# A change to a kernel

A Trainium2 kernel in raw Bass. Each change is traced through the code before it is run; then its result is given, and at the end why.

## The inputs

From the reference program:

~~~python
kernel_name = 'mk_decoder_preln_d1_seqx_r8_2d640b'
~~~

The reference program's inputs, by name, type and shape:

~~~text
x: float32 [8, 128, 512]
ctx_4096: float32 [8, 128, 512]
L0_attn_w_q: float32 [512, 4096]
L0_attn_w_k: float32 [512, 1024]
L0_attn_w_v: float32 [512, 1024]
L0_attn_w_o: float32 [4096, 512]
L0_ffn_gate_qweight: int32 [64, 1376]
L0_ffn_gate_scales: float16 [4, 1376]
L0_ffn_gate_zeros: int32 [4, 172]
L0_ffn_up_qweight: int32 [64, 1376]
L0_ffn_up_scales: float16 [4, 1376]
L0_ffn_up_zeros: int32 [4, 172]
L0_ffn_down_qweight: int32 [172, 512]
L0_ffn_down_scales: float16 [11, 512]
L0_ffn_down_zeros: int32 [11, 64]
~~~

## The kernel

This version passes the check below. Parts that the changes do not touch are left out, as marked.

~~~python
from contextlib import ExitStack
import concourse.bass as bass
from concourse import mybir
ALU = mybir.AluOpType
ACT = mybir.ActivationFunctionType
AX_X = mybir.AxisListType.X
F32 = mybir.dt.float32
# ... lines 8 to 13 stand in the diff
NIBBLES = 8
PRIME = 2
def decoder_kernel(nc, x, ctx_in, w_q, w_k, w_v, w_o,
                   gate_q, gate_s, gate_z, up_q, up_s, up_z, down_q, down_s, down_z, out):
    NB, S, H = x.shape
    T = NB * S
    HC = H // P
    NG = w_k.shape[1] // P
    HG = w_q.shape[1] // w_k.shape[1]
    HALF = 512
    NH = T // HALF
    BH = HALF // S
    INTER = gate_q.shape[1]
    NT = (INTER + P - 1) // P
    SCALE = float(P) ** -0.5
    assert S == P and H == HALF and NH == 2 and HG == 4 and NG % 2 == 0
    HBLK = ["k", "v"] + [f"q{j}" for j in range(HG)]
    BLOCKS = [(u, 1) for u in HBLK] + [(u, 0) for u in HBLK]
    NBLK = len(BLOCKS)
    FILL = {0: [0, 1], 1: [2, 3], 2: [4], 3: [5], 4: [6], 5: [7], 6: [8], 7: [9], 8: [10], 9: [11]}
    TURN_V = {1: 1, 6: 0}
    CTX_FILL = {t: (2 * (t - 2), 2 * (t - 2) + 1) for t in range(2, 2 + NB // 2)}
    SLOTS = NB + 2
    AT_NORM2, AT_SIM, AT_NORM3 = 3, 4, 6
# ... lines 38 to 44 stand in the diff
    FIRST_UNITS = len(HBLK)
    UNITS = len(HBLK) + HG
    with ExitStack() as stack:
        def sem(name):
            return stack.enter_context(nc.semaphore(name))
        def allocator(scope):
            return lambda name, shape, dt=F32: scope.enter_context(nc.sbuf_tensor(name, shape, dt))
        sb = allocator(stack)
        xacc = sb("xacc", [P, NB, H])
        xn = sb("xn", [P, 2, H])
        ident = sb("ident", [P, P])
        causal = sb("causal", [P, P])
        stats = sb("stats", [P, NB, 6])
        meanvar = sb("meanvar", [P, NB, 2])
# ... lines 59 to 71 stand in the diff
        negmax = sb("negmax", [P, 2, HG])
        rowsum = sb("rowsum", [P, 2, HG])
        rowinv = sb("rowinv", [P, 2, HG])
        xmax = sb("xmax", [P, 2])
        xneg = sb("xneg", [P, 2])
        xsum = sb("xsum", [P, 2])
        xinv = sb("xinv", [P, 2])
# ... lines 79 to 84 stand in the diff
        CTX_BANK = [BK_XS] * 4 + [BK_FT] * 4
        def gate_up_bank(r, m, h):
            return 4 * r + 2 * m + h
        with ExitStack() as scope:
            sb = allocator(scope)
            xt_hi = sb("xt_hi", [P, HC, T], F32R)
            xt_lo = sb("xt_lo", [P, HC, T], F32R)
            wq_hi = sb("wq_hi", [P, HG, HC, P], F32R)
            wq_lo = sb("wq_lo", [P, HG, HC, P], F32R)
            wk_hi = sb("wk_hi", [P, HC, P], F32R)
            wk_lo = sb("wk_lo", [P, HC, P], F32R)
            wv_hi = sb("wv_hi", [P, HC, P], F32R)
            wv_lo = sb("wv_lo", [P, HC, P], F32R)
            wq_raw = sb("wq_raw", [P, HC, HG * P])
            wk_raw = sb("wk_raw", [P, HC, P])
            wv_raw = sb("wv_raw", [P, HC, P])
            wo_raw = sb("wo_raw", [P, HG, H])
            wo_hi = sb("wo_hi", [P, HG, H], F32R)
            wo_lo = sb("wo_lo", [P, HG, H], F32R)
            qt = sb("qt", [P, HG, T])
            kt = sb("kt", [P, T])
            vt = sb("vt", [P, HALF])
            v_hi = sb("v_hi", [P, NB, P], F32R)
            v_lo = sb("v_lo", [P, NB, P], F32R)
            probs = sb("probs", [P, 2, HG, P])
            pt_hi = sb("pt_hi", [P, HG, P], F32R)
# ... lines 111 to 117 stand in the diff
            ft_lo = sb("ft_lo", [P, HC, T], F32R)
            f_hi = sb("f_hi", [P, 2, 2, HC, P], F32R)
            f_lo = sb("f_lo", [P, 2, 2, HC, P], F32R)
            with ExitStack() as cross_scope:
                sb = allocator(cross_scope)
# ... lines 123 to 132 stand in the diff
        ld_w = {k: sem(f"ld_w{k}") for k in "qkvo"}
        ld_cx = sem("ld_cx")
        consts_pool = sem("consts_pool")
        consts_dve = sem("consts_dve")
        stat_step = sem("stat_step")
        var_ready = [sem(f"var_ready{i}") for i in range(3)]
        rstd_step = sem("rstd_step")
        rstd_ready = [sem(f"rstd_ready{i}") for i in range(3)]
        ln_ready = [sem(f"ln_ready{i}") for i in range(3)]
        ln_turned = [sem(f"ln_turned{i}") for i in range(3)]
        ln_hi = [sem(f"ln_hi{i}") for i in range(3)]
        ln_lo = [sem(f"ln_lo{i}") for i in range(3)]
        w_hi = sem("w_hi")
        w_lo = sem("w_lo")
        proj_done = sem("proj_done")
        proj_out = sem("proj_out")
        vt_done = sem("vt_done")
        vt_hi = sem("vt_hi")
        vt_lo = sem("vt_lo")
        score_done = sem("score_done")
# ... lines 153 to 155 left out
        exp_done = sem("exp_done")
        inv_ready = sem("inv_ready")
        prob_ready = sem("prob_ready")
        pt_done = sem("pt_done")
        pthi_ready = sem("pthi_ready")
        ptlo_ready = sem("ptlo_ready")
        pv_done = sem("pv_done")
        athi_ready = sem("athi_ready")
        atlo_ready = sem("atlo_ready")
        o_done = sem("o_done")
        o_added = sem("o_added")
        cx_turned = sem("cx_turned")
        cx_out = sem("cx_out")
        xs_done = sem("xs_done")
        xs_max = sem("xs_max")
        xs_neg = sem("xs_neg")
        xs_exp = sem("xs_exp")
        xs_inv = sem("xs_inv")
        xs_prob = sem("xs_prob")
# ... lines 175 to 182 stand in the diff
        gu_done = sem("gu_done")
        sig_ready = sem("sig_ready")
        gs_ready = sem("gs_ready")
        int_ready = sem("int_ready")
        inthi_ready = sem("inthi_ready")
        intlo_ready = sem("intlo_ready")
        down_done = sem("down_done")
        y16_ready = sem("y16_ready")
        y_ready = sem("y_ready")
        stored = sem("stored")
        FIRST_BLOCKS = len(HBLK)
# ... lines 194 to 199 stand in the diff
            if raw:
                return {"k": lambda: wk_raw[:], "v": lambda: wv_raw[:],
                        "q": lambda: wq_raw[:, :, j * P:(j + 1) * P], "o": lambda: wo_raw[:, j]}[kind]()
            return {"k": lambda: (wk_hi[:], wk_lo[:]), "v": lambda: (wv_hi[:], wv_lo[:]),
                    "q": lambda: (wq_hi[:, j], wq_lo[:, j]), "o": lambda: (wo_hi[:, j], wo_lo[:, j])}[kind]()
        def width(n):
            return min(P, INTER - n * P)
        block = stack.enter_context(nc.Block())
        @block.sync
        def _(sp):
            wq_v = w_q.rearrange("(c p) n -> p c n", p=P)
            wk_v = w_k.rearrange("(c p) n -> p c n", p=P)
            wv_v = w_v.rearrange("(c p) n -> p c n", p=P)
            wo_v = w_o.rearrange("(h p) n -> p h n", p=P)
            def load_w(kind, g):
                dst, src = {
                    "q": (wq_raw, lambda: wq_v[:, :, g * HG * P:(g + 1) * HG * P]),
                    "k": (wk_raw, lambda: wk_v[:, :, g * P:(g + 1) * P]),
                    "v": (wv_raw, lambda: wv_v[:, :, g * P:(g + 1) * P]),
# ... lines 219 to 246 stand in the diff
                    load_w("k", 0)
# ... lines 248 to 256 stand in the diff
                    sp.wait_ge(w_lo, before + 1)
                    load_w("k", g + 1)
                    sp.wait_ge(w_lo, before + 2)
                    load_w("v", g + 1)
                    sp.wait_ge(w_lo, before + 2 + HG)
# ... lines 262 to 275 stand in the diff
                sp.dma_start(out[b], xacc[:, b, :]).then_inc(stored, 16)
            sp.wait_ge(stored, 16 * NB)
        @block.tensor
        def _(pe):
            for s in (score_done, pt_done, pv_done, o_done, gu_done):
                pe.sem_inc(s, PRIME)
            def passes(dst, a_hi, a_lo, b_hi, b_lo, start, stop):
                pe.matmul(dst, a_hi, b_hi, start=start, stop=False)
                pe.matmul(dst, a_hi, b_lo, start=False, stop=False)
                return pe.matmul(dst, a_lo, b_hi, start=False, stop=stop)
            def turn_tile(bank, src):
                for c in range(HC):
                    mm = pe.transpose(psum[:, bank, c * P:(c + 1) * P], src[:, c * P:(c + 1) * P], ident[:])
                return mm
            def project(unit, n, bank):
                hi, lo = weight(unit)
                cols = slice(n * HALF, (n + 1) * HALF)
                for c in range(HC):
                    mm = passes(psum[:, bank, :], hi[:, c, :], lo[:, c, :], xt_hi[:, c, cols],
# ... lines 295 to 329 left out
            def turn_context(t, k):
                if t in CTX_FILL:
                    b = CTX_FILL[t][k]
                    if b == 0:
                        pe.wait_ge(ld_cx, 16)
                    elif CTX_BANK[b] == CTX_BANK[b - 1]:
# ... lines 336 to 338 left out
                    turn_tile(CTX_BANK[b], cx[:, b, :]).then_inc(cx_turned, 1)
# ... lines 340 to 350 left out
            def turn_queries(t):
                b = t - AT_NORM2
                if 0 <= b < NB:
# ... lines 354 to 356 left out
                    else:
                        pe.wait_ge(vt_lo, NG * NH)
                    turn_tile(BK_XT, xn[:, b % 2, :]).then_inc(ln_turned[1], 1)
            def cross_output(t):
                b = t - AT_SIM
                if 0 <= b < NB:
# ... lines 363 to 367 left out
                    pe.matmul(psum[:, BK_XC, :], xprobs[:, b % 2, :], cx[:, b, :],
                              start=True, stop=True).then_inc(xc_done, 1)
            def turn_third(t):
                b = t - AT_NORM3
                if 0 <= b < NB:
# ... lines 373 to 377 left out
                    turn_tile(BK_FT, xm[:, b % 2, :]).then_inc(ln_turned[2], 1)
            def group(g, more):
                step, blocks = g * NB, g * NBLK + FIRST_BLOCKS
                for t in range(SLOTS):
# ... lines 382 to 396 left out
                    if t in TURN_V and (more or TURN_V[t] == 1):
# ... lines 398 to 402 left out
                    if not more:
                        turn_context(t, 0)
                    for i in FILL[t]:
                        unit, n = BLOCKS[i]
                        if n == 0 and not more:
# ... lines 408 to 412 left out
                    if not more:
                        cross_scores(t)
                        if t >= EARLY:
# ... lines 416 to 424 left out
                    if t >= 2 and (more or t < EARLY):
                        out_heads(g, t - 2)
                    if not more:
# ... lines 428 to 431 left out
            with pe.Fori(0, LAST) as g:
                group(g, True)
            group(LAST, False)
            def gate_up(n, r, w, m, h):
                pe.wait_ge(flo_ready, n * 2 + m + 1)
                for c in range(HC):
                    cols = slice(h * HALF, (h + 1) * HALF)
                    mm = passes(psum[0:w, gate_up_bank(r, m, h), :], f_hi[:, r, m, c, 0:w],
                                f_lo[:, r, m, c, 0:w], ft_hi[:, c, cols], ft_lo[:, c, cols],
# ... lines 441 to 448 left out
            for t in range(SLOTS, ALL_SLOTS):
# ... lines 450 to 454 left out
                if k < EARLY_TILES * 2:
# ... lines 456 to 460 left out
            for n in range(EARLY_TILES):
                for m in range(2):
                    gate_up(n, n, P, m, 1)
            with pe.Fori(0, (NT - 3 - EARLY_TILES) // 2) as pair:
                for r in range(2):
                    inner_tile(pair * 2 + EARLY_TILES + r, r, P)
            for n in range(NT - 3, NT):
                inner_tile(n, n % 2, width(n))
            last_r = (NT - 1) % 2
            free_last = [gate_up_bank(last_r, m, h) for h in range(NH) for m in range(2)]
            free_first = [b for b in range(NB) if b not in free_last]
            for c in range(NT):
                w, r, m = width(c), (NT + c) % 2, (c // 2) % 2
                pe.wait_ge(flo_ready, 2 * NT + c + 1)
                pe.wait_ge(intlo_ready, c + 1 + PRIME)
                for b in free_first + free_last if c == 0 else range(NB):
                    if c == 0 and b == free_first[0]:
                        pe.wait_ge(int_ready, NT - 1 + PRIME)
                    if c == 0 and b == free_last[0]:
                        pe.wait_ge(int_ready, NT + PRIME)
                    mm = passes(psum[:, b, :], int_hi[0:w, c, b * P:(b + 1) * P], int_lo[0:w, c, b * P:(b + 1) * P],
                                f_hi[0:w, r, m].rearrange("p a b -> p (a b)"),
                                f_lo[0:w, r, m].rearrange("p a b -> p (a b)"), c == 0, c == NT - 1)
                    if c == NT - 1:
                        mm.then_inc(down_done, 1)
                if c < NT - 1:
                    mm.then_inc(gu_done, 1)
        @block.scalar
        def _(act):
# ... lines 490 to 495 left out
            def project_out(unit, n, bank):
                cols = slice(n * HALF, (n + 1) * HALF)
                dst = vt[:] if unit == "v" else kt[:, cols] if unit == "k" else qt[:, int(unit[1:]), cols]
                act.copy(dst, psum[:, bank, :]).then_inc(proj_out, 1)
# ... lines 500 to 505 left out
            def normalise(b, k, dst):
# ... lines 507 to 509 left out
                act.activation(dst[:, b % 2, :], xacc[:, b, :], ACT.Identity, bias=shift[:, b:b + 1],
# ... lines 511 to 546 left out
            def third_norm(t):
                b = t - AT_NORM3
                if 0 <= b < NB:
                    normalise(b, 2, xm)
# ... lines 551 to 562 left out
            def early_first(unit):
                act.wait_ge(fw_ready, unit + 1)
                act.wait_ge(proj_done, CTX_BLOCKS)
                act.copy(f_hi[:, unit // 2, unit % 2], f_w[:, unit % 2]).then_inc(fhi_ready, 1)
            def group(g, more):
                step, blocks = g * NB, g * NBLK + FIRST_BLOCKS
                for t in range(SLOTS):
# ... lines 570 to 575 left out
                    if not more:
# ... lines 577 to 584 left out
                    if t in TURN_V and (more or TURN_V[t] == 1):
# ... lines 586 to 589 left out
                    if not more:
                        context_first(t, 0)
                    for i in FILL[t]:
                        unit, n = BLOCKS[i]
                        if n == 0 and not more:
# ... lines 595 to 601 left out
                    if not more:
                        if t >= EARLY:
# ... lines 604 to 610 left out
                    if not more:
                        if t < EARLY:
# ... lines 613 to 618 left out
                    for unit in SPLIT.get(t, ()):
# ... lines 620 to 624 left out
                        elif more:
# ... lines 626 to 628 left out
            with act.Fori(0, LAST) as g:
                group(g, True)
            group(LAST, False)
# ... lines 632 to 638 left out
            def weight_first(unit, r, m, before, w):
                act.wait_ge(fw_ready, unit + 1)
                act.wait_ge(gu_done, before + PRIME)
                act.copy(f_hi[:, r, m, :, 0:w], f_w[:, m, :, 0:w]).then_inc(fhi_ready, 1)
            def tile_weights(n, r, w):
                for m in range(2):
                    weight_first(n * 2 + m, r, m, n * 2 + m - 3, w)
            def down_weights(c):
                w, r, m = width(c), (NT + c) % 2, (c // 2) % 2
                act.wait_ge(fw_ready, 2 * NT + c + 1)
                act.wait_ge(gu_done, (2 * (NT - 2 + c % 2) + m + 1 if c < 4 else 2 * NT + c - 3) + PRIME)
                act.copy(f_hi[0:w, r, m], f_w[0:w, c % 2]).then_inc(fhi_ready, 1)
            def inner(n, r, w):
                act.wait_ge(gu_done, n * 2 + 1 + PRIME)
                act.wait_ge(int_ready, n + PRIME)
                gate = psum[0:w, 4 * r:4 * r + 2, :].rearrange("p a b -> p (a b)")
                act.activation(f_sig[0:w, :], gate, ACT.Sigmoid).then_inc(sig_ready, 1)
            def inner_first(n, w):
                act.wait_ge(int_ready, n + 1 + PRIME)
                act.copy(int_hi[0:w, bass.ds(n, 1), :].rearrange("p a b -> p (a b)"),
                         f_int[0:w, :]).then_inc(inthi_ready, 1)
            inner(0, 0, P)
            tile_weights(2, 0, P)
            inner_first(0, P)
            inner(1, 1, P)
            inner_first(1, P)
            with act.Fori(0, (NT - 3 - EARLY_TILES) // 2) as pair:
                for r in range(2):
                    n = pair * 2 + EARLY_TILES + r
                    inner(n, r, P)
                    tile_weights(n + 1, 1 - r, P)
                    inner_first(n, P)
            for n in range(NT - 3, NT):
                inner(n, n % 2, width(n))
                if n + 1 < NT:
                    tile_weights(n + 1, (n + 1) % 2, width(n + 1))
                else:
                    down_weights(0)
                inner_first(n, width(n))
            for c in range(1, NT):
                down_weights(c)
            for b in range(NB):
# ... lines 681 to 683 left out
                act.copy(y16[:, b % 2, :], psum[:, b, :]).then_inc(y16_ready, 1)
        @block.gpsimd
        def _(pool):
# ... lines 687 to 694 left out
            pool.iota(z_shift[:], pattern=[[4, NIBBLES]], base=0, channel_multiplier=0).then_inc(consts_pool, 1)
# ... lines 696 to 703 left out
            def inverse_deviation(b, k):
                v, r, n = vareps[:, b:b + 1], rstd[:, b:b + 1], newton[:, b:b + 1]
                pool.wait_ge(var_ready[k], b + 1)
                after(pool.tensor_scalar(v, meanvar[:, b, 1:2], EPS, 1.0, ALU.add, ALU.mult))
                after(pool.tensor_tensor(r, v, halfneg[:], ALU.pow))
                after(pool.tensor_tensor(n, r, r, ALU.mult))
                after(pool.tensor_tensor(n, n, v, ALU.mult))
                after(pool.tensor_scalar(n, n, -0.5, 1.5, ALU.mult, ALU.add))
                after(pool.tensor_tensor(r, r, n, ALU.mult))
                pool.tensor_scalar(shift[:, b:b + 1], meanvar[:, b, 0:1], r, -1.0, ALU.mult,
                                   ALU.mult).then_inc(rstd_ready[k], 1)
            def split_second(unit, count):
                hi, lo = weight(unit)
                pool.wait_ge(w_hi, count)
                pool.tensor_tensor(lo, weight(unit, raw=True), hi.bitcast(F32), ALU.subtract).then_inc(w_lo, 1)
# ... lines 719 to 724 left out
            def group(g, more):
                step, n = g * NB, 0
                for t in range(SLOTS):
                    if t < NB:
                        pool.wait_ge(inv_ready, step + t + 1)
                        pool.tensor_tensor(probs[:, t % 2], probs[:, t % 2],
                                           rowinv[:, t % 2, :].unsqueeze(2).to_broadcast([P, HG, P]),
                                           ALU.mult).then_inc(prob_ready, 1)
                    for unit in SPLIT.get(t, ()):
                        if unit[0] == "o" or more:
                            n += 1
                            split_second(unit, g * UNITS + FIRST_UNITS + n)
                    if not more:
                        cross(t)
                        early(t)
            def cross(t):
                b = t - AT_NORM3 + (1 if t <= SLOTS else 2)
                if 0 <= b < NB:
                    inverse_deviation(b, 2)
                b = t - AT_NORM2 + 1
                if 0 <= b < NB:
# ... lines 746 to 755 stand in the diff
                                   f_hi[:, r, m, :, 0:w].bitcast(F32), ALU.subtract).then_inc(flo_ready, 1)
            def early(t):
# ... lines 758 to 768 stand in the diff
            for t in range(SLOTS, ALL_SLOTS):
                cross(t)
# ... lines 771 to 788 stand in the diff
                at = bass.ds(n, 1)
                pool.tensor_tensor(int_lo[0:w, at, :].rearrange("p a b -> p (a b)"), f_int[0:w, :],
                                   int_hi[0:w, at, :].rearrange("p a b -> p (a b)").bitcast(F32),
                                   ALU.subtract).then_inc(intlo_ready, 1)
            tile_weights(2, 0, P)
            inner_second(0, P)
            inner_second(1, P)
            with pool.Fori(0, (NT - 3 - EARLY_TILES) // 2) as pair:
                for r in range(2):
                    n = pair * 2 + EARLY_TILES + r
                    tile_weights(n + 1, 1 - r, P)
                    inner_second(n, P)
            for n in range(NT - 3, NT):
                if n + 1 < NT:
                    tile_weights(n + 1, (n + 1) % 2, width(n + 1))
                else:
                    down_weights(0)
                inner_second(n, width(n))
            for c in range(1, NT):
                down_weights(c)
        @block.vector
        def _(dve):
            for s in (masked, ptlo_ready, atlo_ready, o_added, int_ready):
                dve.sem_inc(s, PRIME)
            steps = [0]
            def after(ins):
                steps[0] += 1
                ins.then_inc(stat_step, 1)
                dve.wait_ge(stat_step, steps[0])
            def count(b, k):
                after(dve.bn_stats(stats[:, b, :], xacc[:, b, :]))
                dve.bn_aggr(meanvar[:, b, :], stats[:, b, :]).then_inc(var_ready[k], 1)
            def tile_second(b, k, hi, lo, bank):
                dve.wait_ge(ln_hi[k], b + 1)
                cols = slice(b * P, (b + 1) * P)
                dve.tensor_tensor(lo[:, :, cols], psum[:, bank, :].rearrange("p (c t) -> p c t", c=HC),
                                  hi[:, :, cols].bitcast(F32), ALU.subtract).then_inc(ln_lo[k], 1)
# ... lines 826 to 832 left out
            dve.tensor_scalar(q_shift[:], part_i[:], NIBBLES - 1, 2, ALU.bitwise_and,
                              ALU.logical_shift_left).then_inc(consts_dve, 1)
            def v_second(n):
                dve.tensor_tensor(v_lo[:, n * BH:(n + 1) * BH, :],
                                  psum[:, BK_VT, :].rearrange("p (a b) -> p a b", a=BH),
                                  v_hi[:, n * BH:(n + 1) * BH, :].bitcast(F32),
                                  ALU.subtract).then_inc(vt_lo, 1)
            dve.wait_ge(vt_hi, 1)
            v_second(0)
            def cross_max(t):
                b = t - AT_SIM
                if 0 <= b < NB:
                    r = slice(b % 2, b % 2 + 1)
                    dve.wait_ge(xs_done, b + 1)
                    dve.tensor_reduce(xmax[:, r], psum[:, BK_XS, 0:P], AX_X, ALU.max).then_inc(xs_max, 1)
                    dve.wait_ge(xs_max, b + 1)
                    dve.tensor_scalar(xneg[:, r], xmax[:, r], -SCALE, None, ALU.mult).then_inc(xs_neg, 1)
            def cross_inverse(t):
                b = t - AT_SIM
                if 0 <= b < NB:
                    r = slice(b % 2, b % 2 + 1)
                    dve.wait_ge(xs_exp, b + 1)
                    dve.reciprocal(xinv[:, r], xsum[:, r]).then_inc(xs_inv, 1)
                    dve.wait_ge(xs_inv, b + 1)
                    dve.tensor_scalar(xprobs[:, b % 2, :], xprobs[:, b % 2, :], xinv[:, r], None,
                                      ALU.mult).then_inc(xs_prob, 1)
            def third_second(t):
                b = t - AT_NORM3
                if 0 <= b < NB:
                    tile_second(b, 2, ft_hi, ft_lo, BK_FT)
            def add_heads(g, u):
# ... lines 864 to 873 stand in the diff
                count(u, 1)
            def cross_last(t):
                b = t - AT_NORM3 + 1
                if 0 <= b < NB:
                    dve.wait_ge(xc_done, b + 1)
                    dve.tensor_tensor(xacc[:, b, :], psum[:, BK_XC, :], xacc[:, b, :],
                                      ALU.add).then_inc(x_added, 1)
                    dve.wait_ge(x_added, b + 1)
                    count(b, 2)
            def group(g, more):
                step = g * NB
                for t in range(SLOTS + 1 if more else SLOTS):
                    if t < NB:
                        r = t % 2
                        dve.wait_ge(score_done, step + t + 1 + PRIME)
                        dve.wait_ge(pt_done, step + t - 1 + PRIME)
                        dve.tensor_tensor(probs[:, r], psum[:, BK_S, :].rearrange("p (a b) -> p a b", a=HG),
                                          causal[:].unsqueeze(1).to_broadcast([P, HG, P]),
                                          ALU.add).then_inc(masked, 1)
# ... lines 893 to 895 left out
                        dve.tensor_scalar(negmax[:, r, :], rowmax[:, r, :], -SCALE, None,
                                          ALU.mult).then_inc(neg_ready, 1)
                    if 1 <= t <= NB:
                        u = t - 1
                        dve.wait_ge(pthi_ready, step + u + 1)
                        dve.tensor_tensor(pt_lo[:], psum[:, BK_T, :].rearrange("p (a b) -> p a b", a=HG),
                                          pt_hi[:].bitcast(F32), ALU.subtract).then_inc(ptlo_ready, 1)
                    if not more:
                        cross_max(t)
                    if t >= 3 and (more or t < EARLY):
                        add_heads(g, t - 3)
                    if t < NB:
                        dve.wait_ge(exp_done, step + t + 1)
                        dve.reciprocal(rowinv[:, t % 2, :], rowsum[:, t % 2, :]).then_inc(inv_ready, 1)
                    if not more:
                        cross_inverse(t)
                        if t > AT_SIM:
                            cross_last(t)
                        if t == EARLY - 1:
                            dve.wait_ge(o_added, step + t - 2 + PRIME)
                            count(t - 3, 1)
                        if t >= EARLY:
                            add_and_count(g, t - 2)
# ... lines 919 to 926 stand in the diff
                        dve.tensor_tensor(at_lo[:, u % 2], psum[:, BK_PV, :].rearrange("p (a b) -> p a b", a=HG),
                                          at_hi[:, u % 2].bitcast(F32), ALU.subtract).then_inc(atlo_ready, 1)
                    if not more:
# ... lines 930 to 969 stand in the diff
            for t in range(SLOTS, ALL_SLOTS):
                cross_max(t)
                cross_inverse(t)
                if t == SLOTS:
# ... lines 974 to 989 stand in the diff
                dve.wait_ge(sig_ready, n + 1)
                dve.tensor_tensor(f_sig[0:w, :], gate, f_sig[0:w, :], ALU.mult).then_inc(gs_ready, 1)
                dve.wait_ge(gs_ready, n + 1)
# ... lines 993 to 1013 stand in the diff
                dve.tensor_tensor(xacc[:, b, :], xacc[:, b, :], y16[:, b % 2, :], ALU.add).then_inc(y_ready, 1)
_INS = ["x", "ctx_4096", "L0_attn_w_q", "L0_attn_w_k", "L0_attn_w_v", "L0_attn_w_o",
        "L0_ffn_gate_qweight", "L0_ffn_gate_scales", "L0_ffn_gate_zeros",
        "L0_ffn_up_qweight", "L0_ffn_up_scales", "L0_ffn_up_zeros",
        "L0_ffn_down_qweight", "L0_ffn_down_scales", "L0_ffn_down_zeros"]
def kernel(**inputs):
    import numpy as np
    import concourse.bacc as bacc
    from concourse.bass_utils import run_bass_kernel_spmd
    nc = bacc.Bacc("TRN2", target_bir_lowering=False, num_devices=1)
    arrays, args = {}, []
    for name in _INS:
        a = np.ascontiguousarray(inputs[name])
        arrays[f"in_{name}"] = a
        args.append(nc.dram_tensor(f"in_{name}", a.shape, mybir.dt.from_np(a.dtype), kind="ExternalInput").ap())
    shape = inputs["x"].shape
    args.append(nc.dram_tensor("out_0", shape, F32, kind="ExternalOutput").ap())
    decoder_kernel(nc, *args)
    got = run_bass_kernel_spmd(nc, [arrays], core_ids=[0])
    return got.results[0]["out_0"]
~~~

## The check

Each version is built for the chip and then run in the instruction-level simulator with its race detector on. The run must end, and the outputs must be finite and agree with the reference within bounds. A version can fail by a data race, a semaphore race, a deadlock, NaN or inf, wrong values, a read of memory that it has not written, or a refusal by the build. The simulator fills memory that was never written with NaN and refuses most reads of bytes that still belong to an earlier tile.

## Change 1, to the kernel above

~~~diff
--- before.py
+++ after.py
@@ -8,6 +8,7 @@
 F32R = mybir.dt.float32r
 F16 = mybir.dt.float16
 I32 = mybir.dt.int32
+I8 = mybir.dt.int8
 P = 128
 EPS = 1e-5
 MASKED = -1e30
@@ -38,7 +39,10 @@
     ALL_SLOTS = NB + AT_NORM3
     EARLY = 4
     EARLY_TILES = 2
-    EARLY_UNPACK = {0: 0, 1: 1, 8: 2, 9: 3}
+    STRIPS = 2 * HC + (NT + 1) // 2
+    STEPS = 4
+    STRIP_LOADS = 16 * 4
+    assert STRIPS == 2 * (NG - 1) and 2 * H <= INTER and INTER % (2 * NIBBLES) == 0
     EARLY_SCALE = {1: 0, 2: 1, 8: 2, 9: 3}
     EARLY_SECOND = {4: 0, 5: 1, 9: 2, 10: 3}
     SPLIT = {0: ["o0", "o1"], 1: ["o2", "o3"], 2: ["k"], 3: ["v"], 4: ["q0"], 5: ["q1"], 6: ["q2"], 7: ["q3"]}
@@ -59,13 +63,9 @@
         vareps = sb("vareps", [P, NB])
         shift = sb("shift", [P, NB])
         halfneg = sb("halfneg", [P, 1])
-        xm = sb("xm", [P, 2, H])
-        f_q = sb("f_q", [P, 2, 2, HC, P], I32)
-        f_z = sb("f_z", [P, 2, 2, HC, P // NIBBLES], I32)
         f_s = sb("f_s", [P, 2, 2, HC, P], F16)
-        f_zn = sb("f_zn", [P, HC, P], I32)
-        f_m = sb("f_m", [P, 2, HC, P])
         f_w = sb("f_w", [P, 2, HC, P])
+        m8 = sb("m8", [P, STRIPS, INTER], I8)
         rstd = sb("rstd", [P, NB])
         newton = sb("newton", [P, NB])
         rowmax = sb("rowmax", [P, 2, HG])
@@ -79,6 +79,19 @@
         part_i = sb("part_i", [P, 1], I32)
         q_shift = sb("q_shift", [P, 1], I32)
         z_shift = sb("z_shift", [P, NIBBLES], I32)
+        with ExitStack() as scope:
+            sb = allocator(scope)
+            u_q = sb("u_q", [P, 2, INTER], I32)
+            u_zn = sb("u_zn", [P, INTER], I32)
+            u_z = sb("u_z", [P, 2, INTER // NIBBLES], I32)
+        with ExitStack() as scope:
+            sb = allocator(scope)
+            f_sig = sb("f_sig", [P, T])
+            f_int = sb("f_int", [P, T])
+            y16 = sb("y16", [P, 2, H], F16)
+        sb = allocator(stack)
+        cx = sb("cx", [P, NB, H])
+        sb("behind_cx", [P, 3 * INTER + 2 * INTER // NIBBLES - NB * H], I32)
         psum = stack.enter_context(nc.psum_tensor("psum", [P, 8, HALF], F32))
         BK_S, BK_T, BK_PV, BK_O, BK_VT, BK_PROJ = 0, 2, 4, 6, 1, (3, 5)
         BK_XT, BK_XS, BK_XC, BK_FT = BK_VT, 7, 3, 5
@@ -111,7 +124,6 @@
             pt_lo = sb("pt_lo", [P, HG, P], F32R)
             at_hi = sb("at_hi", [P, 2, HG, P], F32R)
             at_lo = sb("at_lo", [P, 2, HG, P], F32R)
-            cx = sb("cx", [P, NB, H])
         with ExitStack() as scope:
             sb = allocator(scope)
             ft_hi = sb("ft_hi", [P, HC, T], F32R)
@@ -123,10 +135,8 @@
                 cxt = sb("cxt", [P, HC, T])
                 query_t = sb("query_t", [P, 2, HC, P])
                 xprobs = sb("xprobs", [P, 2, P])
+                xm = sb("xm", [P, 2, H])
             sb = allocator(scope)
-            f_sig = sb("f_sig", [P, T])
-            f_int = sb("f_int", [P, T])
-            y16 = sb("y16", [P, 2, H], F16)
             int_hi = sb("int_hi", [P, NT, T], F32R)
             int_lo = sb("int_lo", [P, NT, T], F32R)
         ld_x = [sem(f"ld_x{b}") for b in range(NB)]
@@ -175,8 +185,8 @@
         xc_done = sem("xc_done")
         x_added = sem("x_added")
         ld_f = [sem(f"ld_f{i}") for i in range(2)]
-        fq_step = sem("fq_step")
-        fm_ready = sem("fm_ready")
+        ld_u = [sem(f"ld_u{i}") for i in range(2)]
+        unpacked = sem("unpacked")
         fw_ready = sem("fw_ready")
         fhi_ready = sem("fhi_ready")
         flo_ready = sem("flo_ready")
@@ -194,6 +204,8 @@
         CTX_BLOCKS = NG * NBLK
         LAST = NG - 1
         ATT = NG * NB
+        TILE_LOADS = 16 * 2
+        DOWN_LOADS = 16
         TILES = NB
         def weight(unit, raw=False):
             kind, j = unit[0], int(unit[1:] or 0)
@@ -219,28 +231,38 @@
                     "o": (wo_raw, lambda: wo_v[:, g * HG:(g + 1) * HG, :]),
                 }[kind]
                 sp.dma_start(dst[:], src()).then_inc(ld_w[kind], 16)
-            def load_ffn(n):
+            def load_strip(i):
+                r = i % 2
+                if i < 2 * HC:
+                    m, c = divmod(i, HC)
+                    q, z = ((gate_q, gate_z), (up_q, up_z))[m]
+                    halves = [(q[c * P // NIBBLES:(c + 1) * P // NIBBLES], z[c:c + 1], P, k * INTER // 2, k * INTER // 2,
+                               INTER // 2) for k in range(2)]
+                elif 2 * (i - 2 * HC) + 1 < NT:
+                    c0 = 2 * (i - 2 * HC)
+                    halves = [(down_q[c * P // NIBBLES:(c + 1) * P // NIBBLES], down_z[c:c + 1], P, 0, (c - c0) * H, H)
+                              for c in (c0, c0 + 1)]
+                else:
+                    w = width(NT - 1)
+                    c = NT - 1
+                    halves = [(down_q[c * P // NIBBLES:(c * P + w) // NIBBLES], down_z[c:c + 1], w, k * H // 2, k * H // 2,
+                               H // 2) for k in range(2)]
+                for q, z, rows, at, to, n in halves:
+                    sp.dma_start(u_q[0:rows, r, to:to + n],
+                                 q[:, at:at + n].unsqueeze(1).to_broadcast([rows // NIBBLES, NIBBLES, n])
+                                 ).then_inc(ld_u[r], 16)
+                    sp.dma_start(u_z[0:rows, r, to // NIBBLES:(to + n) // NIBBLES],
+                                 z[:, at // NIBBLES:(at + n) // NIBBLES].to_broadcast([rows, n // NIBBLES])
+                                 ).then_inc(ld_u[r], 16)
+            def load_scales(n):
                 r, c0, w = n % 2, n * P, width(n)
-                for m, (q, s, z) in enumerate(((gate_q, gate_s, gate_z), (up_q, up_s, up_z))):
-                    for c in range(HC):
-                        rows = q[c * P // NIBBLES:(c + 1) * P // NIBBLES, c0:c0 + w]
-                        sp.dma_start(f_q[:, r, m, c, 0:w],
-                                     rows.unsqueeze(1).to_broadcast([P // NIBBLES, NIBBLES, w])
-                                     ).then_inc(ld_f[r], 16)
+                for m, s in enumerate((gate_s, up_s)):
                     sp.dma_start(f_s[:, r, m, :, 0:w],
                                  s[:, c0:c0 + w].unsqueeze(0).to_broadcast([P, HC, w])).then_inc(ld_f[r], 16)
-                    zc, zw = c0 // NIBBLES, w // NIBBLES
-                    sp.dma_start(f_z[:, r, m, :, 0:zw],
-                                 z[:, zc:zc + zw].unsqueeze(0).to_broadcast([P, HC, zw])).then_inc(ld_f[r], 16)
             def load_down(c):
                 r, w = (NT + c) % 2, width(c)
-                rows = down_q[c * P // NIBBLES:(c * P + w) // NIBBLES, :]
-                sp.dma_start(f_q[0:w, r, 0].rearrange("p a b -> p (a b)"),
-                             rows.unsqueeze(1).to_broadcast([w // NIBBLES, NIBBLES, H])).then_inc(ld_f[r], 16)
                 sp.dma_start(f_s[0:w, r, 0].rearrange("p a b -> p (a b)"),
                              down_s[c:c + 1, :].to_broadcast([w, H])).then_inc(ld_f[r], 16)
-                sp.dma_start(f_z[0:w, r, 0].rearrange("p a b -> p (a b)"),
-                             down_z[c:c + 1, :].to_broadcast([w, H // NIBBLES])).then_inc(ld_f[r], 16)
             for b in range(NB):
                 sp.dma_start(xacc[:, b, :], x[b]).then_inc(ld_x[b], 16)
                 if b == BH - 1:
@@ -248,9 +270,10 @@
                     load_w("v", 0)
                     load_w("q", 0)
             load_w("o", 0)
-            load_ffn(0)
-            load_ffn(1)
-            sp.dma_start(cx[:], ctx_in.rearrange("b c s -> c b s")).then_inc(ld_cx, 16)
+            load_strip(0)
+            load_strip(1)
+            load_scales(0)
+            load_scales(1)
             for g in range(NG):
                 before = g * UNITS + (0 if g == 0 else HG)
                 if g + 1 < NG:
@@ -262,14 +285,18 @@
                     load_w("q", g + 1)
                     sp.wait_ge(w_lo, g * UNITS + FIRST_UNITS + HG)
                     load_w("o", g + 1)
+                for i in (2 * g + 2, 2 * g + 3):
+                    if i < STRIPS:
+                        sp.wait_ge(unpacked, STEPS * (i - 1))
+                        load_strip(i)
+                if g == LAST - 1:
+                    sp.wait_ge(unpacked, STEPS * STRIPS)
+                    sp.dma_start(cx[:], ctx_in.rearrange("b c s -> c b s")).then_inc(ld_cx, 16)
             for n in range(2, NT):
-                sp.wait_ge(fm_ready, 2 * (n - 1))
                 sp.wait_ge(fw_ready, 2 * (n - 1))
-                load_ffn(n)
+                load_scales(n)
             for c in range(NT):
-                done = 2 * (NT - 1) if c == 0 else 2 * NT + c - 1
-                sp.wait_ge(fm_ready, done)
-                sp.wait_ge(fw_ready, done)
+                sp.wait_ge(fw_ready, 2 * (NT - 1) if c == 0 else 2 * NT + c - 1)
                 load_down(c)
             for b in range(NB):
                 sp.wait_ge(y_ready, b + 1)
@@ -746,10 +773,6 @@
                     inverse_deviation(b, 1)
                 if t == SLOTS:
                     inverse_deviation(t - AT_NORM3 + 2, 2)
-            def scaled(unit, m, r, w):
-                pool.wait_ge(fm_ready, unit + 1)
-                pool.tensor_tensor(f_w[:, m, :, 0:w], f_m[:, m, :, 0:w], f_s[:, r, m, :, 0:w],
-                                   ALU.mult).then_inc(fw_ready, 1)
             def second(unit, m, r, w):
                 pool.wait_ge(fhi_ready, unit + 1)
                 pool.tensor_tensor(f_lo[:, r, m, :, 0:w], f_w[:, m, :, 0:w],
@@ -758,11 +781,6 @@
                 if t in EARLY_SECOND:
                     unit = EARLY_SECOND[t]
                     second(unit, unit % 2, unit // 2, P)
-                if t in EARLY_SCALE:
-                    unit = EARLY_SCALE[t]
-                    if unit >= 2:
-                        pool.wait_ge(flo_ready, unit - 1)
-                    scaled(unit, unit % 2, unit // 2, P)
             with pool.Fori(0, LAST) as g:
                 group(g, True)
             group(LAST, False)
@@ -771,18 +789,11 @@
                 early(t)
             def tile_weights(n, r, w):
                 for m in range(2):
-                    pool.wait_ge(flo_ready, n * 2 + m - 1)
-                    scaled(n * 2 + m, m, r, w)
-                for m in range(2):
                     second(n * 2 + m, m, r, w)
             def down_weights(c):
-                w, r, unit, m = width(c), (NT + c) % 2, 2 * NT + c, c % 2
-                pool.wait_ge(fm_ready, unit + 1)
-                pool.wait_ge(flo_ready, unit - 1)
-                pool.tensor_tensor(f_w[0:w, m], f_m[0:w, m], f_s[0:w, r, 0], ALU.mult).then_inc(fw_ready, 1)
-                pool.wait_ge(fhi_ready, unit + 1)
-                k = (c // 2) % 2
-                pool.tensor_tensor(f_lo[0:w, r, k], f_w[0:w, m], f_hi[0:w, r, k].bitcast(F32),
+                w, r, k = width(c), (NT + c) % 2, (c // 2) % 2
+                pool.wait_ge(fhi_ready, 2 * NT + c + 1)
+                pool.tensor_tensor(f_lo[0:w, r, k], f_w[0:w, c % 2], f_hi[0:w, r, k].bitcast(F32),
                                    ALU.subtract).then_inc(flo_ready, 1)
             def inner_second(n, w):
                 pool.wait_ge(inthi_ready, n + 1)
@@ -864,10 +875,27 @@
                 dve.wait_ge(o_done, g * NB + u + 1 + PRIME)
                 dve.tensor_tensor(xacc[:, u, :], psum[:, BK_O, :], xacc[:, u, :],
                                   ALU.add).then_inc(o_added, 1)
-            def early_unpack(t):
-                if t in EARLY_UNPACK:
-                    n, m = divmod(EARLY_UNPACK[t], 2)
-                    unpack(m, n % 2, P, (n // 2 + 1) * TILE_LOADS, 2 * n + m, 3 * (2 * n + m), n + m > 0)
+            def unpack_step(g, t):
+                r, k = divmod(t, STEPS)
+                done = g * (2 * STEPS) + t
+                q, zn = u_q[:, r, :], u_zn[:].rearrange("p (a b) -> p a b", b=NIBBLES)
+                words = INTER // NIBBLES
+                if k == 0:
+                    dve.wait_ge(ld_u[r], g * STRIP_LOADS + STRIP_LOADS)
+                    dve.tensor_scalar(q, q, q_shift[:, 0:1], 15, ALU.logical_shift_right,
+                                      ALU.bitwise_and).then_inc(unpacked, 1)
+                elif k == 1:
+                    dve.wait_ge(unpacked, done)
+                    dve.tensor_tensor(zn, u_z[:, r, :].unsqueeze(2).to_broadcast([P, words, NIBBLES]),
+                                      z_shift[:].unsqueeze(1).to_broadcast([P, words, NIBBLES]),
+                                      ALU.logical_shift_right).then_inc(unpacked, 1)
+                elif k == 2:
+                    dve.wait_ge(unpacked, done)
+                    dve.tensor_scalar(u_zn[:], u_zn[:], 15, None, ALU.bitwise_and).then_inc(unpacked, 1)
+                else:
+                    dve.wait_ge(unpacked, done)
+                    dve.scalar_tensor_tensor(m8[:, bass.ds(g * 2 + r, 1), :].rearrange("p a b -> p (a b)"),
+                                             q, -1.0, u_zn[:], ALU.add, ALU.subtract).then_inc(unpacked, 1)
             def add_and_count(g, u):
                 add_heads(g, u)
                 dve.wait_ge(o_added, g * NB + u + 1 + PRIME)
@@ -919,8 +947,6 @@
                     if t in TURN_V and (more or TURN_V[t] == 1):
                         dve.wait_ge(vt_hi, g * NH + (3 - TURN_V[t]))
                         v_second(TURN_V[t])
-                    if not more and t < EARLY:
-                        early_unpack(t)
                     if 1 <= t <= NB:
                         u = t - 1
                         dve.wait_ge(athi_ready, step + u + 1)
@@ -930,40 +956,22 @@
                         if t == EARLY - 1:
                             add_and_count(g, t - 2)
                         third_second(t)
-                        if t >= EARLY:
-                            early_unpack(t)
+                        early_scale(t)
+                    elif t < 2 * STEPS:
+                        unpack_step(g, t)
+            def scaled(n, m, r, w, uses):
+                dve.wait_ge(ld_f[r], uses * TILE_LOADS + TILE_LOADS)
+                dve.tensor_tensor(f_w[:, m, :, 0:w], m8[:, m * HC:(m + 1) * HC, bass.ds(n * P, w)],
+                                   f_s[:, r, m, :, 0:w], ALU.mult).then_inc(fw_ready, 1)
+            def early_scale(t):
+                if t in EARLY_SCALE:
+                    unit = EARLY_SCALE[t]
+                    if unit >= 2:
+                        dve.wait_ge(flo_ready, unit - 1)
+                    else:
+                        dve.wait_ge(unpacked, STEPS * STRIPS)
+                    scaled(unit // 2, unit % 2, unit // 2, P, 0)
             dve.wait_ge(consts_dve, 1)
-            TILE_LOADS = 16 * 2 * (HC + 2)
-            DOWN_LOADS = 16 * 3
-            def unpack(m, r, w, loads, unit, group_step, free, down=False):
-                dve.wait_ge(ld_f[r], loads)
-                if down:
-                    q, z = f_q[0:w, r, 0], f_z[0:w, r, 0].rearrange("p a b -> p (a b)")
-                    zn, dst = f_zn[0:w].rearrange("p a b -> p (a b)"), f_m[0:w, m]
-                    zb = z.unsqueeze(2).to_broadcast([w, H // NIBBLES, NIBBLES])
-                    zo = zn.rearrange("p (a b) -> p a b", b=NIBBLES)
-                    sh = z_shift[0:w].unsqueeze(1).to_broadcast([w, H // NIBBLES, NIBBLES])
-                    zn = f_zn[0:w]
-                    rows = w
-                else:
-                    zw = w // NIBBLES
-                    q, z = f_q[:, r, m, :, 0:w], f_z[:, r, m, :, 0:zw]
-                    zn, dst = f_zn[:, :, 0:w], f_m[:, m, :, 0:w]
-                    zb = z.unsqueeze(3).to_broadcast([P, HC, zw, NIBBLES])
-                    zo = zn.rearrange("p c (a b) -> p c a b", b=NIBBLES)
-                    sh = z_shift[:].unsqueeze(1).unsqueeze(1).to_broadcast([P, HC, zw, NIBBLES])
-                    rows = P
-                if free:
-                    dve.wait_ge(fm_ready, unit)
-                dve.tensor_scalar(q, q, q_shift[0:rows, 0:1], 15, ALU.logical_shift_right,
-                                  ALU.bitwise_and).then_inc(fq_step, 1)
-                dve.tensor_tensor(zo, zb, sh, ALU.logical_shift_right).then_inc(fq_step, 1)
-                dve.wait_ge(fq_step, group_step + 2)
-                dve.tensor_scalar(zn, zn, 15, None, ALU.bitwise_and).then_inc(fq_step, 1)
-                dve.wait_ge(fq_step, group_step + 3)
-                if not isinstance(unit, int) or unit >= 2:
-                    dve.wait_ge(fw_ready, unit - 1)
-                dve.scalar_tensor_tensor(dst, q, -1.0, zn, ALU.add, ALU.subtract).then_inc(fm_ready, 1)
             with dve.Fori(0, LAST) as g:
                 group(g, True)
             group(LAST, False)
@@ -974,16 +982,17 @@
                     cross_last(t)
                 cross_last(t + 1)
                 third_second(t)
-            for m in range(2):
-                unpack(m, 0, P, 2 * TILE_LOADS, 4 + m, 3 * (4 + m), True)
             def tile_weights(n, r, w, uses):
                 for m in range(2):
-                    unpack(m, r, w, uses * TILE_LOADS + TILE_LOADS, n * 2 + m, n * 6 + 3 * m, True)
+                    dve.wait_ge(flo_ready, n * 2 + m - 1)
+                    scaled(n, m, r, w, uses)
             def down_weights(c):
-                r = (NT + c) % 2
-                tiles = (NT + 1 - r) // 2
-                loads = tiles * TILE_LOADS + (c // 2 + 1) * DOWN_LOADS
-                unpack(c % 2, r, width(c), loads, 2 * NT + c, 6 * NT + 3 * c, True, down=True)
+                w, r, unit, m = width(c), (NT + c) % 2, 2 * NT + c, c % 2
+                dve.wait_ge(ld_f[r], (NT + 1 - r) // 2 * TILE_LOADS + (c // 2 + 1) * DOWN_LOADS)
+                dve.wait_ge(flo_ready, unit - 1)
+                dve.tensor_tensor(f_w[0:w, m].rearrange("p a b -> p (a b)"),
+                                  m8[0:w, 2 * HC + c // 2, (c % 2) * H:(c % 2 + 1) * H],
+                                  f_s[0:w, r, 0].rearrange("p a b -> p (a b)"), ALU.mult).then_inc(fw_ready, 1)
             def inner(n, r, w):
                 gate = psum[0:w, 4 * r:4 * r + 2, :].rearrange("p a b -> p (a b)")
                 up = psum[0:w, 4 * r + 2:4 * r + 4, :].rearrange("p a b -> p (a b)")
@@ -993,21 +1002,21 @@
                 dve.wait_ge(gu_done, n * 2 + 2 + PRIME)
                 dve.wait_ge(intlo_ready, n + PRIME)
                 dve.tensor_tensor(f_int[0:w, :], up, f_sig[0:w, :], ALU.mult).then_inc(int_ready, 1)
-            for n in range(EARLY_TILES):
-                inner(n, n, P)
-                unpack(n, 1, P, 2 * TILE_LOADS, 6 + n, 3 * (6 + n), True)
+            inner(0, 0, P)
+            tile_weights(2, 0, P, 1)
+            inner(1, 1, P)
             with dve.Fori(0, (NT - 3 - EARLY_TILES) // 2) as pair:
                 for r in range(2):
                     n = pair * 2 + EARLY_TILES + r
-                    tile_weights(n + 2, r, P, pair + 2)
+                    tile_weights(n + 1, 1 - r, P, pair + 1 + r)
                     inner(n, r, P)
             for n in range(NT - 3, NT):
-                if n + 2 < NT:
-                    tile_weights(n + 2, n % 2, width(n + 2), (n + 2) // 2)
+                if n + 1 < NT:
+                    tile_weights(n + 1, (n + 1) % 2, width(n + 1), (n + 1) // 2)
                 else:
-                    down_weights(n + 2 - NT)
+                    down_weights(0)
                 inner(n, n % 2, width(n))
-            for c in range(2, NT):
+            for c in range(1, NT):
                 down_weights(c)
             for b in range(NB):
                 dve.wait_ge(y16_ready, b + 1)
~~~

### Trace

**Step 1. The diff in order.**
- Constants: `I8`, `STRIPS`, `STEPS = 4`, `STRIP_LOADS = 64` and an assert are added. `EARLY_UNPACK` goes.
- SBUF: `f_q`, `f_z`, `f_zn`, `f_m` go. `m8` (int8) comes. `u_q/u_zn/u_z`, `f_sig/f_int/y16` and `cx` share one region, padded by `behind_cx`. `xm` moves to the cross scope.
- Semaphores: `ld_u[2]` and `unpacked` replace `fq_step` and `fm_ready`.
- SP: `load_strip` and `load_scales` replace `load_ffn`. `load_down` shrinks. The `cx` load moves to g = LAST-1.
- Pool: the scaling multiply leaves.
- DVE: `unpack_step`, `scaled` and `early_scale` come. The tile schedule becomes one ahead instead of two.

**Step 2. Sizes.** H = 512, T = 1024, NB = 8, HC = 4. The assert gives 8 + (NT+1)//2 = 2(NG-1). NG is even, and the pair loops need an odd NT. NT = 11 with NG = 8 fits: STRIPS = 14. INTER is a multiple of 16 above 1280, for example 1376, whose last width is 96. Those example numbers are used below.

**Step 3. Space.** Stack scope in bytes: xacc 16384, xn 4096, ident and causal 1024, f_s 4096, f_w 4096, m8 14·1376 = 19264, shared region (3·1376+344)·4 = 17888, small ones about 590; sum about 67440. Attention scope: xt 32768, wq 16384, wk/wv 8192, raw q/k/v 12288, wo_raw 8192, wo 16384, qt 16384, kt 4096, vt 2048, v 8192, probs 4096, pt 4096, at 8192; sum 141312. The total is about 208750. The Trainium skill's SBUF page leaves about 208 KiB, 212992 bytes, so roughly 4200 remain. INTER = 1408 adds under 900. The later scope needs 49152 + 90112 = 139264, which is less. It fits.

**Step 4. Strip loads.** Each strip issues 2 halves × 2 DMAs, so 64 on `ld_u[r]`. Strip 0: columns 0..687 and 688..1375, z words 0..85 and 86..171. Strip 8: down chunks 0 and 1 at `to` 0 and 512. Strip 13: 2·5+1 = 11 is not below 11, so chunk 10 comes as two halves of 256 with 96 rows, again 4 DMAs. The wait `g * STRIP_LOADS + STRIP_LOADS` matches at g = 0, 3, 6 (64, 256, 448). Can a later strip fill this count? `sp.wait_ge(unpacked, STEPS * (i - 1))` for i = 2 needs 4, the end of strip 0. For i = 13 it needs 48, the end of strip 11. One load per slot is in flight.

**Step 5. Are unwritten bytes unpacked?** Down strips fill columns 0..1023 and strip 13 only rows 0..95, yet the unpack covers all 128 × 1376. Both slots were fully written by strips 0..7, and `u_zn` is written whole at k = 1. The leftovers are finite and no down read takes columns from 1024 up or rows above w.

**Step 6. Unpack steps.** At k = 0 the DVE shifts `q` in place after `ld_u`. At k = 1 `wait_ge(unpacked, done)` covers the previous strip's k = 3 read of `u_zn`. At k = 2 and k = 3 the same wait covers k = 0 through 2. For g = 3, t = 5, done = 29: 28 for seven strips' worth and one more. The last, g = 6, t = 7, ends at 56. The values q-1-z lie in -16..14, inside int8. The ALU is fp32, so they are exact. The output is SBUF and all operands start at partition 0, so no quadrant hang applies. `elif t < 2 * STEPS` runs only in the `more` groups, 7 groups × 2 strips = 14.

**Step 7. Can SP block the weights?** In iteration 1, SP loads k, v, q, o for group 2 and then waits for unpacked 12 and 16, reached in DVE group 1 at t = 3 and t = 7. Those unpack steps need strips 2 and 3, issued in iteration 0. The next weights, for group 3, are split in group 2 from t = 2. No cycle arises.

**Step 8. The cx load over the unpack buffers.** `sp.wait_ge(unpacked, STEPS * STRIPS)` is 56, so all DVE reads of `u_*` are over, and their DMAs were consumed through `ld_u`. At g = 6 all weight loads for group 7 were already issued, so waiting there starves nobody.

**Step 9. f_sig over cx.** The ACT writes `f_sig` after `gu_done >= 1 + PRIME`. Is `cx` still read? PE reads it in `turn_context` and `cross_output`, the last at t = 11, inside `range(SLOTS, ALL_SLOTS)`. The h = 1 halves are issued after that loop, and the skill's tensor page has matmuls completing in program order. The incrementing line of `gate_up` is left out; ACT reads both halves after that count, which needs the h = 1 matmul. `f_int` also follows `gu_done`; `y16` is later.

**Step 10. xm over wo_raw.** `xm` sits at offset 70656..74752, inside `wo_raw` (69632..77824). Its write at t = 6 follows `rstd_ready[2]`, which follows `x_added`, the cross path and the output heads of tile 0, whose matmuls use all four hi/lo splits of `wo`. So the reads of `wo_raw` precede it. `int_hi` now begins at `cxt`'s offset, and its writes follow `int_ready`, hence PE's cross reads.

**Step 11. Scale loads.** Two DMAs per tile is 32 = `TILE_LOADS`. Tile 2: uses 1, wait 64. Pair 0: tile 3 uses 1, tile 4 uses 2. Pair 2, r = 1: tile 8 uses 4, slot 0. Tail: tile 9 uses 4, tile 10 uses 5, then down 0. Down 0: slot 1, 5·32+16. Down 1: slot 0, 6·32+16. `load_scales(n)` waits 2(n-1), both units of tile n-2. `load_down(0)` waits 20 (tile 9) and `load_down(1)` 22 (tile 10).

**Step 12. f_w reuse.** Unit u overwrites the half of u-2 and waits `flo_ready >= u-1`. Unit 2 waits 1, unit 5 waits 4, unit 24 waits 23. Pool's `second` waits `fhi_ready`, so ACT's read is covered too. The same count holds for down.

**Step 13. New order of the engines.** At t = 8 DVE needs `flo_ready` 1, from pool t = 4. The ACT placement of `early_first` is left out; its printed waits for unit 0 are `fw_ready` 1, from DVE t = 1, and `proj_done` `CTX_BLOCKS`, from PE t = 3, so the count likely arrives without needing DVE's t = 8. After the slots: DVE inner 0, tile 2, inner 1; ACT inner 0, tile 2, `inner_first(0)`, inner 1. Inner 1 needs `inner_second(0)`, which pool does after tile 2, which needs only DVE's tile 2. Pair 0: DVE scales tile 3 after pool's units 4 and 5; ACT's inner 2 needs int_ready of tile 1, already behind. Tail: DVE down 0 waits flo 21, from pool's tile 10. Down 1 follows inner 10 on DVE, and ACT's `inner_first(10)` precedes its down 1. No cycle.

**Step 14. Indexing.** `m8[:, m * HC:(m + 1) * HC, ds(n * P, w)]` matches strip m·HC+c. Down uses strip 8 + c//2 and half c%2: c = 10 gives strip 13, columns 0..511. The int8 times fp16 product into fp32 is an ordinary DVE form. `scaled` is defined before the group loop calls it.

**Step 15. Weighing.** No fault was found. The riskiest new access is the overlay of `cx` on the unpack buffers, closed by `sp.wait_ge(unpacked, STEPS * STRIPS)`. What remains is the unseen ACT placement and the roughly 4 KiB of room. The forecast is a pass.

Verdict before the run: it passes the check (chance of passing: 82 in 100).

### Result

The version passed the check. It also gave the right result on a Trainium2 chip.

## Why change 1 passed

A near version was refused by the build:

~~~text
AssertionError: ran out of SBUF while allocating tensor at_lo (dt.float32r[128, 2, 4, 128]); need 4096B, have 3904B (base=225440, top=229344)
  line 1041, in kernel: decoder_kernel(nc, *args)
  line 127, in decoder_kernel: at_lo = sb("at_lo", [P, 2, HG, P], F32R)
  line 55, in <lambda>: return lambda name, shape, dt=F32: scope.enter_context(nc.sbuf_tensor(name, shape, dt))
~~~

From that version to this one (the hunks that bear on the fault; 8 others are left out):

~~~diff
--- before.py
+++ after.py
@@ -64,5 +64,4 @@
         shift = sb("shift", [P, NB])
         halfneg = sb("halfneg", [P, 1])
-        xm = sb("xm", [P, 2, H])
         f_s = sb("f_s", [P, 2, 2, HC, P], F16)
         f_w = sb("f_w", [P, 2, HC, P])
@@ -137,4 +136,5 @@
                 query_t = sb("query_t", [P, 2, HC, P])
                 xprobs = sb("xprobs", [P, 2, P])
+                xm = sb("xm", [P, 2, H])
             sb = allocator(scope)
             int_hi = sb("int_hi", [P, NT, T], F32R)
~~~

The tightest place is SBUF. In the near version `xm = sb("xm", [P, 2, H])` stands in the outer stack, live together with every attention buffer. It takes 2·512·4 = 4096 bytes. The message gives `at_lo`, the last attention buffer, a need of 4096 bytes with 3904 left (base 225440, top 229344), 192 short.

This version allocates `xm` in `cross_scope`, where it reuses attention bytes. Everything behind it slides down 4096, so `at_lo` ends at 225440 and 3904 bytes stay free. The scaling that moved from Pool to DVE allocates nothing, so only the `xm` lines bear on the message. The rule, that all simultaneously live tensors must end below top, comes from the message.

The price is aliasing. By its offset `xm` now lies inside `wo_raw`. Its first write is in `third_norm` at t = 6 of the last group. The last reads of `wo_raw` are the `o0` to `o3` splits of that group, at t = 0 and 1. The `o` product, `o_added`, the cross path, `x_added` and `inverse_deviation(b, 2)` lie between. The ACT wait itself is left out.

Another alias, `cx` over `u_q` and `u_zn` (its 16384 bytes end before `u_z` when INTER is 1376), is held by `sp.wait_ge(unpacked, STEPS * STRIPS)`: 56, reached only after the last strip's `scalar_tensor_tensor`. A version without that wait was not run.

The trace in hindsight. The forecast was right. Step 3 decided it by adding up the attention scope in bytes, with steps 8 to 10 on the new aliases. Step 3 is false where it says "roughly 4200 remain": by the message's addresses, less the 4096 bytes of `xm`, 3904 remain. The sum still fits. The pass settles the doubt over room. Step 5 is loose where it says that down strips fill columns 0..1023: strip 13 fills only 0..511, and chunk 10 reads no more. Step 13 is false where it says that pool's tile 2 needs only DVE's tile 2: `second` waits for `fhi_ready`, so it also needs ACT's tile 2 copies, which wait for `gu_done`; that adds no cycle. The unseen ACT placement in step 13 caused no deadlock in the run. Step 9 rested on the left-out `gate_up` increment, step 10 on the left-out waits in `normalise`, and step 13 on the left-out placement of `early_first`.

To carry over. When a change adds large resident buffers, add up in bytes everything live in the fullest scope. For each buffer moved into a later scope to make room, find whose bytes it now takes and the wait chain from their last read to its first write.
